# A change to a kernel

A Trainium2 kernel in raw Bass. Each change is traced through the code before it is run; then its result is given, and at the end why.

## The inputs

From the reference program:

~~~python
kernel_name = 'mk_macaron_d2_jaxref_r8_04b47e'
~~~

The reference program's inputs, by name, type and shape:

~~~text
L0_attn_x: float32 [8, 1024, 128]
L0_attn_W_in: float32 [128, 512]
L0_attn_conv_w: float32 [256, 1, 4]
L0_attn_W_x: float32 [256, 32]
L0_attn_W_dt: float32 [16, 256]
L0_attn_b_dt: float32 [256]
L0_attn_W_Bp: float32 [16, 256]
L0_attn_D_param: float32 [256]
L0_attn_W_out: float32 [256, 128]
L0_ffn_ln_w: float32 [128]
L0_ffn_Wg: float32 [128, 8]
L0_ffn_bg: float32 [8]
L0_ffn_W1a: float32 [8, 128, 512]
L0_ffn_b1a: float32 [8, 512]
L0_ffn_W1b: float32 [8, 128, 512]
L0_ffn_b1b: float32 [8, 512]
L0_ffn_W2: float32 [8, 512, 128]
L0_ffn_b2: float32 [8, 128]
L1_attn_in_proj_w: float32 [512, 128]
L1_attn_conv_w: float32 [256, 1, 4]
L1_attn_conv_b: float32 [256]
L1_attn_x_proj_w: float32 [192, 64]
L1_attn_dt_proj_w: float32 [256, 16]
L1_attn_dt_proj_b: float32 [256]
L1_attn_A_log: float32 [256, 16]
L1_attn_Dskip: float32 [256]
L1_attn_out_proj_w: float32 [128, 256]
L1_ffn_router_w: float32 [8, 128]
L1_ffn_w1: float32 [8, 128, 512]
L1_ffn_w2: float32 [8, 512, 128]
~~~

## The kernel

This version passes the check below. Parts that the changes do not touch are left out, as marked.

~~~python
import numpy as np
import concourse.bass as bass
from concourse import mybir
from contextlib import ExitStack, contextmanager
F32 = mybir.dt.float32
BF16 = mybir.dt.bfloat16
I32 = mybir.dt.int32
ALU = mybir.AluOpType
ACT = mybir.ActivationFunctionType
AX = mybir.AxisListType
P = 128
D = 128
SEQS = 8
SEQ = 1024
TOK = SEQS * SEQ
NT = TOK // P
E = 8
# ... lines 18 to 25 left out
GRP = 4
# ... lines 27 to 29 left out
CONV = 4
def wait(eng, sem, value):
    if isinstance(value, int) and value <= 0:
        return
    eng.wait_ge(sem, value)
# ... lines 35 to 46 left out
def at(t, size=1):
    return slice(t * size, (t + 1) * size) if isinstance(t, int) else bass.ds(t * size, size)
# ... lines 49 to 58 left out
def layer_semaphores(nc):
    before = nc.snapshot_sems()
# ... lines 61 to 64 left out
def load_and_constants(nc, c, x_dram):
    with ExitStack() as ctx:
# ... lines 67 to 83 left out
        def _(pool):
            link = chain(pool, pool_step)
            link(nc.gpsimd.memset(c.ident[:, :], 0.0))
            link(nc.gpsimd.affine_select(out=c.ident[:, :], in_=c.ident[:, :], compare_op=ALU.not_equal,
                                         fill=1.0, base=0, pattern=[[-1, P]], channel_multiplier=1))
            link(nc.gpsimd.memset(c.before[:, :], 1.0))
            link(nc.gpsimd.affine_select(out=c.before[:, :], in_=c.before[:, :], compare_op=ALU.is_gt,
                                         fill=0.0, base=0, pattern=[[1, P]], channel_multiplier=-1))
# ... lines 92 to 143 left out
def moe(nc, c, tag, gated, w, gather):
# ... lines 145 to 148 left out
    with ExitStack() as ctx:
        def sb(name, shape, dt=F32):
            return ctx.enter_context(nc.sbuf_tensor(f"{tag}_{name}", shape, dt))
        def sem(name):
            return nc.alloc_semaphore(f"{tag}_{name}")
# ... lines 154 to 157 left out
        weight, get_i = c.weight, c.get_i
# ... lines 159 to 179 left out
        with ExitStack() as rc:
            def rsb(name, shape, dt=F32):
                return rc.enter_context(nc.sbuf_tensor(f"{tag}_{name}", shape, dt))
# ... lines 183 to 210 left out
            tps = [rc.enter_context(nc.psum_tensor(f"{tag}_tps{u}", [P, GRP * P], F32)) for u in range(2)]
            lps = rc.enter_context(nc.psum_tensor(f"{tag}_lps", [P, NT * E], F32))
            pre_ps = rc.enter_context(nc.psum_tensor(f"{tag}_pre", [P, NT * E], F32))
            tot_ps = rc.enter_context(nc.psum_tensor(f"{tag}_tot", [P, NT * E], F32))
            src_ps = rc.enter_context(nc.psum_tensor(f"{tag}_src", [P, ROWS // P], F32))
# ... lines 216 to 218 left out
            def rsem(name):
                return nc.alloc_semaphore(f"{tag}_{name}")
# ... lines 221 to 373 left out
            def _(pe):
                pe.wait_ge(gate_loaded, 48 if gated else 16)
                def turn(g, slot):
                    pe.wait_ge(xs_ready, g * GRP + GRP)
                    wait(pe, copied, g - 1)
                    for k in range(GRP):
                        ins = nc.tensor.transpose(tps[slot % 2][:, at(k, P)], xs[:, slot, k, :], c.ident[:, :])
                    ins.then_inc(transposed, 1)
                def logits(g, slot):
                    pe.wait_ge(copied, g + 1)
                    for k in range(GRP):
                        ins = nc.tensor.matmul(lps[:, at(g * GRP + k, E)], xcT[:, slot % 2, at(k, P)], gate_w[:, :],
# ... lines 386 to 401 left out
                def sort(g, slot, last=False):
# ... lines 403 to 405 left out
                    for j in range(2 * GRP):
                        ins = nc.tensor.matmul(src_ps[:, :], is_low[:, slot, j % 2, j // 2, :], is_high[:, slot, j, :],
# ... lines 408 to 418 left out
            def _(act):
# ... lines 420 to 423 left out
                def scale(g, slot):
# ... lines 425 to 427 left out
                    for k in range(GRP):
                        nc.scalar.activation(xs[:, slot, k:k + 1, :], xc[:, slot % 2, k:k + 1, :], ACT.Copy,
                                             scale=rstd[:, at(g * GRP + k)]).then_inc(xs_ready, 1)
# ... lines 431 to 475 left out
        with ExitStack() as rc:
            def rsb(name, shape, dt=F32):
                return rc.enter_context(nc.sbuf_tensor(f"{tag}_{name}", shape, dt))
            def bank(name):
                return rc.enter_context(nc.psum_tensor(f"{tag}_{name}", [P, 2, BLK], F32))
            def rsem(name):
                return nc.alloc_semaphore(f"{tag}_{name}")
            rows = rsb("rows", [P, 2, 2, D])
# ... lines 484 to 493 left out
            Y_ps = [rc.enter_context(nc.psum_tensor(f"{tag}_Y_ps{u}", [P, 2, D], F32)) for u in range(2)]
# ... lines 495 to 526 left out
            def _(pe):
                def turn(b, slot):
                    pe.wait_ge(rows_loaded[slot], fills(b) * 32 + 32)
                    wait(pe, rowsT_ready, b)
                    for r in range(2):
                        ins = nc.tensor.transpose(T_ps[:, r, 0:P], rows[:, slot, r, :], c.ident[:, :])
                    ins.then_inc(rows_used, 1)
                def up(b, slot, h):
                    for j in range(2):
                        f = 2 * h + j
                        ins = nc.tensor.matmul(A_ps[h][:, j, :], own[:, slot, W1A + f * P:W1A + (f + 1) * P],
                                               rowsT[:, slot, :], start=True, stop=True)
                    ins.then_inc(a_ready, 1)
                    if gated:
                        for j in range(2):
                            f = 2 * h + j
                            ins = nc.tensor.matmul(B_ps[h][:, j, :], own[:, slot, W1B + f * P:W1B + (f + 1) * P],
                                                   rowsT[:, slot, :], start=True, stop=True)
                        ins.then_inc(b_ready, 1)
                def down(b, slot):
# ... lines 547 to 549 left out
                    for r in range(2):
                        for f in range(FC):
                            ins = nc.tensor.matmul(Y_ps[slot][:, r, :], hid[:, slot, f, at(r, P)],
# ... lines 553 to 575 left out
            def _(act):
# ... lines 577 to 580 left out
                def silu(b, slot, h):
                    act.wait_ge(a_ready, b * 2 + h + 1)
                    if gated:
                        wait(act, hid_ready, b * 2 + h - 1)
                        for j in range(2):
                            f = 2 * h + j
                            ins = nc.scalar.activation(act_a[:, h, j, :], A_ps[h][:, j, :], ACT.Silu,
# ... lines 588 to 606 left out
            def _(dve):
# ... lines 608 to 621 left out
                def mul(b, slot, h):
# ... lines 623 to 625 left out
                    for j in range(2):
                        f = 2 * h + j
                        ins = nc.vector.scalar_tensor_tensor(
# ... lines 629 to 679 left out
        with ExitStack() as rc:
            got = rc.enter_context(nc.sbuf_tensor(f"{tag}_got", [P, 2, 2, GRP, D], F32))
            stage_i = rc.enter_context(nc.sbuf_tensor(f"{tag}_stage_g", [P, 2, 2, GRP], I32))
            index_staged = nc.alloc_semaphore(f"{tag}_gindex_staged")
            begun = nc.alloc_semaphore(f"{tag}_get_begun")
            gathered = [nc.alloc_semaphore(f"{tag}_gathered{u}") for u in range(2)]
            added = nc.alloc_semaphore(f"{tag}_added")
# ... lines 687 to 701 left out
            def _(dve):
                def fill(g, slot):
                    wait(dve, gathered[slot], (g // 2) * per)
                    for k in range(2):
                        nc.vector.tensor_copy(stage_i[:, slot, k, :], get_i[k][:, at(g, GRP)]).then_inc(index_staged, 1)
                def add(g, slot, last=False):
# ... lines 708 to 710 left out
                    for k in range(2):
                        for j in range(GRP):
                            t = g * GRP + j
                            nc.vector.scalar_tensor_tensor(
                                out=c.x[:, at(t), :], in0=got[:, slot, k, j, :].unsqueeze(1), scalar=weight[k][:, at(t)],
                                in1=c.x[:, at(t), :], op0=ALU.mult, op1=ALU.add).then_inc(added, 1)
                        if k == 0:
                            dve.wait_ge(added, g * 2 * GRP + GRP)
# ... lines 719 to 726 left out
class Combined:
    TILES = SEQ // P
    LINKS = 7
    def __init__(self, nc, c, tag, sb, got):
        self.nc, self.c, self.got = nc, c, got
        self.mean = sb("mean", [P, NT])
        self.rstd = sb("rstd", [P, NT])
        self.index = sb("got_index", [P, 2, self.TILES], I32)
# ... lines 735 to 738 left out
        def sem(name):
            return nc.alloc_semaphore(f"{tag}_{name}")
        self.index_staged, self.begun, self.gathered = sem("index_staged"), sem("get_begun"), sem("gathered")
        self.added, self.stat_step, self.link_step = sem("added"), sem("stat_step"), sem("stat_link")
        self.var_ready, self.root_ready, self.summed = sem("var_ready"), sem("root_ready"), sem("summed")
    def gather(self, pool, s):
        nc, n = self.nc, self.TILES
        wait(pool, self.added, s * 2 * n)
        for k in range(2):
            nc.gpsimd.tensor_copy(self.index[:, k, :], self.c.get_i[k][:, at(s, n)]).then_inc(self.index_staged, 1)
        pool.wait_ge(self.index_staged, s * 2 + 2)
        pool.sem_inc(self.begun, 1)
        for j in range(n):
            for k in range(2):
                pool.indirect_dma_start(self.got[:, k, j, :], None, self.c.rows_out,
                                        bass.IndirectOffsetOnAxis(self.index[:, k, j:j + 1], 0)
                                        ).then_inc(self.gathered, 16)
    def link(self, dve, s, i, ins):
        ins.then_inc(self.link_step, 1)
        dve.wait_ge(self.link_step, s * self.LINKS + i + 1)
    def add(self, dve, s):
        nc, c, n = self.nc, self.c, self.TILES
        dve.wait_ge(self.gathered, s * (2 * n * 16) + 2 * n * 16)
        for k in range(2):
            for j in range(n):
                t = s * n + j
                nc.vector.scalar_tensor_tensor(
                    out=c.x[:, at(t), :], in0=self.got[:, k, j, :].unsqueeze(1), scalar=c.weight[k][:, at(t)],
                    in1=c.x[:, at(t), :], op0=ALU.mult, op1=ALU.add).then_inc(self.added, 1)
            dve.wait_ge(self.added, s * 2 * n + (k + 1) * n)
        dve.sem_inc(self.summed, 1)
# ... lines 770 to 787 left out
def gated_scan(nc, c, tag, w):
    NS = 16
    HC = SEQ // 512
    PAIR = 2 * NS
    with ExitStack() as ctx:
        def sb(name, shape, dt=F32):
            return ctx.enter_context(nc.sbuf_tensor(f"{tag}_{name}", shape, dt))
        def sem(name):
            return nc.alloc_semaphore(f"{tag}_{name}")
        got = sb("got", [P, 2, SEQ // P, D])
# ... lines 798 to 821 left out
        ROLES = {"turned": (1, 2), "proj": (2, 4 * HC), "low": (1, HC), "wide": (2, 2 * HALVES * HC), "out": (2, 2)}
        ps = {r: [ctx.enter_context(nc.psum_tensor(f"{tag}_{r}{i}", [P, 512], F32)) for i in range(n)]
              for r, (n, _) in ROLES.items()}
        full = {r: [sem(f"{r}{i}_full") for i in range(n)] for r, (n, _) in ROLES.items()}
        free = {r: [sem(f"{r}{i}_free") for i in range(n)] for r, (n, _) in ROLES.items()}
        class Use:
            def __init__(self, role, s, k):
                n, uses = ROLES[role]
                self.before = s * (uses // n) + k // n
                self.ps, self.full, self.free = ps[role][k % n], full[role][k % n], free[role][k % n]
            def fill(self, pe):
                wait(pe, self.free, self.before)
            def read(self, eng):
                eng.wait_ge(self.full, self.before + 1)
            def taken(self, eng):
                eng.wait_ge(self.free, self.before + 1)
# ... lines 838 to 850 left out
        def _(sp):
            def load(dst, src, **kw):
                sp.dma_start(dst, src, **kw).then_inc(loaded, 16)
# ... lines 854 to 859 left out
            sp.wait_ge(cleared, 3)
# ... lines 861 to 884 left out
        def _(pe):
            pe.wait_ge(loaded, LOADS)
            def turn_rows(s):
                for g in range(2):
# ... lines 889 to 891 left out
                    for k in range(GRP):
                        ins = nc.tensor.transpose(use.ps[:, at(k, P)], xn[:, g * GRP + k, :], c.ident[:, :])
                    ins.then_inc(use.full, 1)
            def project_in(s):
                Use("turned", s, 1).taken(pe)
                for m in range(2 * HALVES):
                    for cc in range(HC):
                        use = Use("proj", s, m * HC + cc)
                        use.fill(pe)
                        nc.tensor.matmul(use.ps[:, :], w_in[:, at(m, P)], xnT[:, at(cc, 512)],
                                         start=True, stop=True).then_inc(use.full, 1)
            def middle(s, slot):
                pe.wait_ge(u_ready, s * HALVES + HALVES)
                for cc in range(HC):
                    use = Use("low", s, cc)
                    use.fill(pe)
                    for h in range(HALVES):
                        ins = nc.tensor.matmul(use.ps[0:PAIR, :], w_x[:, h, :], u[slot][:, h, at(cc, 512)],
                                               start=(h == 0), stop=(h == HALVES - 1))
                    ins.then_inc(use.full, 1)
                Use("low", s, HC - 1).taken(pe)
                k = 0
                for wt in (w_dt, w_b):
                    for h in range(HALVES):
                        for cc in range(HC):
# ... lines 917 to 919 left out
                            nc.tensor.matmul(use.ps[:, :], wt[:, at(h, P)], xp[:, at(cc, 512)],
                                             start=True, stop=True).then_inc(use.full, 1)
            def project_out(s):
                pe.wait_ge(y_gated, s * HALVES + HALVES)
                for g in range(2):
                    use = Use("out", s, g)
                    use.fill(pe)
                    for j in range(GRP):
                        for h in range(HALVES):
                            ins = nc.tensor.matmul(use.ps[:, at(j, P)], y[:, h, at(g * GRP + j, P)], w_out[:, h, :],
                                                   start=(h == 0), stop=(h == HALVES - 1))
                    ins.then_inc(use.full, 1)
# ... lines 932 to 944 left out
        def _(act):
            act.wait_ge(loaded, LOADS)
            act.wait_ge(cleared, 1)
            def rows_turned(s):
                for g in range(2):
# ... lines 950 to 954 left out
                    nc.scalar.copy(xnT[:, at(g, 512)], use.ps[:, :]).then_inc(use.free, 1)
            def projected(s, slot):
                wait(act, conv_ready, s * HALVES)
                wait(act, u_ready, s * HALVES)
                for m in range(HALVES):
                    for cc in range(HC):
                        use = Use("proj", s, m * HC + cc)
                        use.read(act)
                        nc.scalar.copy(xpad[:, m, CONV - 1 + cc * 512:CONV - 1 + (cc + 1) * 512], use.ps[:, :]).then_inc(xpad_ready, 1)
                        nc.scalar.activation(conv[:, m, at(cc, 512)], use.ps[:, :], ACT.Copy,
                                             scale=taps[:, m, CONV - 1:CONV]).then_inc(use.free, 1)
                wait(act, y_gated, (s - 1) * HALVES)
                for m in range(HALVES):
                    for cc in range(HC):
                        use = Use("proj", s, (HALVES + m) * HC + cc)
                        use.read(act)
                        nc.scalar.activation(z[slot][:, m, at(cc, 512)], use.ps[:, :], ACT.Silu).then_inc(use.free, 1)
# ... lines 972 to 975 left out
            def middle(s):
                for cc in range(HC):
                    use = Use("low", s, cc)
                    use.read(act)
                    if cc == 0 and not (isinstance(s, int) and s == 0):
                        for k in (2 * HALVES * HC - 2, 2 * HALVES * HC - 1):
                            Use("wide", s - 1, k).read(act)
                    nc.scalar.copy(xp[:, at(cc, 512)], use.ps[0:PAIR, :]).then_inc(use.free, 1)
# ... lines 984 to 1002 left out
        def _(dve):
            dve.wait_ge(loaded, LOADS)
            def normalise(s):
                combined.invert(dve, s)
                if not (isinstance(s, int) and s == 0):
                    Use("turned", s - 1, 1).read(dve)
                for j in range(SEQ // P):
                    t = s * (SEQ // P) + j
                    nc.vector.tensor_scalar(xn[:, j:j + 1, :], c.x[:, at(t), :], mean[:, at(t)], rstd[:, at(t)],
                                            ALU.subtract, ALU.mult).then_inc(xn_ready, 1)
            def convolve(s):
                for m in range(HALVES):
                    for cc in range(HC):
                        Use("proj", s, m * HC + cc).taken(dve)
                    dve.wait_ge(xpad_ready, s * HALVES * HC + (m + 1) * HC)
                    for k in range(CONV - 2, -1, -1):
                        ins = nc.vector.scalar_tensor_tensor(out=conv[:, m, :], in0=xpad[:, m, k:k + SEQ],
                                                             scalar=taps[:, m, k:k + 1], in1=conv[:, m, :],
                                                             op0=ALU.mult, op1=ALU.add)
                        if k > 0:
                            ins.then_inc(conv_step, 1)
                            dve.wait_ge(conv_step, s * 4 + m * 2 + (CONV - 1 - k))
                    ins.then_inc(conv_ready, 1)
            def middle(s, slot):
                wait(dve, scanned, s * HALVES)
                k = 0
                for h in range(HALVES):
                    for cc in range(HC):
                        use = Use("wide", s, k)
                        k += 1
                        use.read(dve)
                        nc.vector.tensor_scalar(keep[:, h, at(cc, 512)], use.ps[:, :], dt_b[:, h:h + 1], 20.0,
                                                ALU.add, ALU.min).then_inc(use.free, 1)
                for h in range(HALVES):
                    for cc in range(HC):
                        use = Use("wide", s, k)
                        k += 1
                        use.read(dve)
                        nc.vector.tensor_tensor(ub[:, h, at(cc, 512)], use.ps[:, :], u[slot][:, h, at(cc, 512)],
                                                ALU.mult).then_inc(use.free, 1)
            def scan(s, slot):
# ... lines 1044 to 1051 left out
                if not (isinstance(s, int) and s == 0):
                    for g in range(2):
                        Use("out", s - 1, g).read(dve)
# ... lines 1055 to 1061 left out
            def add_out(s):
                for g in range(2):
                    use = Use("out", s, g)
                    use.read(dve)
                    t = s * 2 + g
                    nc.vector.tensor_tensor(c.x[:, at(t, GRP), :], c.x[:, at(t, GRP), :],
                                            use.ps[:, :].rearrange("p (j d) -> p j d", j=GRP), ALU.add).then_inc(use.free, 1)
            def turn(s, slot, first, last):
# ... lines 1070 to 1074 left out
                if not last:
                    convolve(s + 1)
                if not first:
                    add_out(s - 1)
# ... lines 1079 to 1083 left out
            convolve(0)
            turns(dve, turn)
            scan(SEQS - 1, 1)
            add_out(SEQS - 1)
def selective_scan(nc, c, tag, w):
    NS = 16
    HC = SEQ // 512
    TILES = SEQ // P
    ALLN = HALVES * NS
    PAIR = 2 * NS
    RING = 3
    STEPS = SEQS * ALLN
    with ExitStack() as ctx:
        def sb(name, shape, dt=F32):
            return ctx.enter_context(nc.sbuf_tensor(f"{tag}_{name}", shape, dt))
        def sem(name):
            return nc.alloc_semaphore(f"{tag}_{name}")
        def ps(name, width):
            return ctx.enter_context(nc.psum_tensor(f"{tag}_{name}", [P, width], F32))
        bc_rows = nc.dram_tensor(f"{tag}_bc_rows", [2, HALVES, 2, 2, NS, SEQ], F32, kind="Internal").ap()
# ... lines 1104 to 1113 left out
        got = sb("got", [P, 2, TILES, D])
        index = sb("index", [P, 2, TILES], I32)
        stats = sb("stats", [P, TILES, 6])
        moments = sb("moments", [P, TILES, 2])
        rstd = sb("rstd", [P, TILES])
        spread = sb("spread", [P, TILES])
        minus_half = sb("minus_half", [P, TILES])
        shift = sb("shift", [P, TILES])
        xn = sb("xn", [P, TILES, D])
        xnT = sb("xnT", [D, CONV - 1 + SEQ])
        u = [sb(f"u{i}", [P, HALVES, SEQ]) for i in range(2)]
        z = sb("z", [P, HALVES, SEQ])
        y = sb("y", [P, HALVES, SEQ])
        xd = sb("xd", [3 * PAIR, HALVES, SEQ])
        delta = [sb(f"delta{i}", [P, HALVES, SEQ]) for i in range(2)]
        du = [sb(f"du{i}", [P, HALVES, SEQ]) for i in range(2)]
        e = sb("e", [P, HALVES, SEQ])
        e1 = sb("e1", [P, HALVES, SEQ])
        taps = e[:, :, :].rearrange("p h t -> p (h t)")[:, 0:CONV * INNER].rearrange("p (k i) -> p k i", k=CONV)
        w_u = e1[:, 0, 0:INNER]
        B_row = [sb(f"B_row{i}", [P, SEQ]) for i in range(RING)]
        C_row = [sb(f"C_row{i}", [P, SEQ]) for i in range(RING)]
        dBu = [sb(f"dBu{i}", [P, SEQ]) for i in range(RING)]
        prod = [sb(f"prod{i}", [P, SEQ]) for i in range(2)]
        dA = [ps(f"dA{i}", SEQ) for i in range(2)]
        y_ps = ps("y_ps", SEQ)
        banks = [ps(f"bank{i}", 512) for i in range(2)]
        loaded, cleared, conv_taps, decay_ready = sem("loaded"), sem("cleared"), sem("conv_taps"), sem("decay_ready")
        index_staged, gathered, added, stat_done = sem("index_staged"), sem("gathered"), sem("added"), sem("stat_done")
# ... lines 1143 to 1145 left out
        B_loaded = [sem(f"B_loaded{i}") for i in range(RING)]
        C_loaded = [sem(f"C_loaded{i}") for i in range(RING)]
        dA_ready, dBu_ready, scanned, prod_ready = sem("dA_ready"), sem("dBu_ready"), sem("scanned"), sem("prod_ready")
        prod_used, y_ready, y_gated = sem("prod_used"), sem("y_ready"), sem("y_gated")
        full = [sem(f"bank{i}_full") for i in range(2)]
        free = [sem(f"bank{i}_free") for i in range(2)]
# ... lines 1152 to 1157 stand in the diff
                order += [("z", s, k) for k in range(HALVES * HC)]
            if t < SEQS:
                order += [("turned", t, g) for g in range(2)]
                for role in ("conv", "xd", "dt"):
                    order += [(role, t, k) for k in range(HALVES * HC)]
        place = {key: i for i, key in enumerate(order)}
        class Use:
            def __init__(self, role, s, k):
# ... lines 1166 to 1173 stand in the diff
                eng.wait_ge(self.free, self.before + 1)
        def windows(step, slot, step_last=False):
            for s in range(-1, SEQS + 1):
                for i in range(ALLN):
                    if 0 <= s < SEQS and not step_last:
                        step(s * ALLN + i)
                    slot(s, s + 1 if s + 1 < SEQS else None, i)
                    if 0 <= s < SEQS and step_last:
                        step(s * ALLN + i)
# ... lines 1183 to 1187 left out
        def _(sp):
            def load(dst, src, **kw):
                sp.dma_start(dst, src, **kw).then_inc(loaded, 16)
# ... lines 1191 to 1193 left out
            load(taps, w["taps"].rearrange("(a k) i -> a k i", a=1).to_broadcast([P, CONV, INNER]))
# ... lines 1195 to 1198 left out
            sp.wait_ge(cleared, 5)
            for h in range(HALVES):
                for j in range(2):
                    head, rows = 2 * h + j, at(j, P // 2)
                    load(w_xd[rows, h, :, j, :], w["w_x"][:, head, :].rearrange("d (k n) -> d k n", k=3))
                    load(w_dt[at(j, NS), h, rows], w["w_dt"][:, head, :])
            def load_B(q):
                if q >= STEPS:
# ... lines 1207 to 1237 stand in the diff
                            load_B(q)
                            load_C(q)
                if s == -1 and i == ALLN - 1:
                    for q in range(RING, RING + 2):
                        load_B(q)
            sp.wait_ge(loaded, LOADS)
            windows(step, slot)
        @block.gpsimd
        def _(pool):
# ... lines 1247 to 1249 left out
            nc.gpsimd.memset(minus_one[:, :], -1.0).then_inc(cleared, 1)
            nc.gpsimd.memset(minus_half[:, :], -0.5).then_inc(cleared, 1)
            def stage_index(t):
                wait(pool, gathered, t * 16 * 2 * TILES)
                for k in range(2):
                    nc.gpsimd.tensor_copy(index[:, k, :], c.get_i[k][:, at(t, TILES)]).then_inc(index_staged, 1)
# ... lines 1256 to 1262 stand in the diff
                pool.wait_ge(spread_ready, t * 2 + 2)
                nc.gpsimd.tensor_tensor(rstd[:, :], spread[:, :], minus_half[:, :], ALU.pow).then_inc(norm_step, 1)
                pool.wait_ge(norm_step, t * 2 + 1)
                nc.gpsimd.tensor_tensor(shift[:, :], shift[:, :], rstd[:, :], ALU.mult).then_inc(norm_step, 1)
            def soften(t, h, i):
                done = t * 4 * HALVES + 4 * h
                if i == 0:
                    pool.wait_ge(soft_act, t * 6 + 6)
                    nc.gpsimd.tensor_tensor(e[:, h, :], e[:, h, :], e1[:, h, :], ALU.subtract).then_inc(soft_pool, 1)
                elif i == 1:
                    pool.wait_ge(soft_pool, done + 1)
                    nc.gpsimd.tensor_tensor(e[:, h, :], e[:, h, :], du[t % 2][:, h, :], ALU.add).then_inc(soft_pool, 1)
                elif i == 2:
                    pool.wait_ge(soft_pool, done + 2)
                    nc.gpsimd.tensor_tensor(delta[t % 2][:, h, :], delta[t % 2][:, h, :], e[:, h, :],
                                            ALU.add).then_inc(soft_pool, 1)
                else:
                    pool.wait_ge(soft_pool, done + 3)
                    pool.wait_ge(u_ready, t + 1)
                    nc.gpsimd.tensor_tensor(du[t % 2][:, h, :], delta[t % 2][:, h, :], u[t % 2][:, h, :],
                                            ALU.mult).then_inc(soft_pool, 1)
            def gate(s, h):
                pool.wait_ge(y_ready, s * HALVES + h + 1)
                pool.wait_ge(z_ready, s + 1)
                nc.gpsimd.tensor_tensor(y[:, h, :], y[:, h, :], z[:, h, :], ALU.mult).then_inc(y_gated, 1)
            def input_of(q):
# ... lines 1289 to 1295 stand in the diff
                                        ALU.mult).then_inc(dBu_ready, 1)
            def step(q):
                input_of(q + 2)
            def slot(s, t, i):
                if s >= 1 and i == 1:
                    gate(s - 1, 1)
                if 0 <= s < SEQS and i == 17:
                    gate(s, 0)
                if t is not None and t + 1 < SEQS:
                    if i == 4:
                        stage_index(t + 1)
                    if 5 <= i < 5 + 2 * TILES:
# ... lines 1308 to 1317 stand in the diff
            pool.wait_ge(cleared, 5)
            stage_index(0)
            for i in range(2 * TILES):
                gather(0, i)
            windows(step, slot)
        @block.tensor
        def _(pe):
            def reduce(q):
# ... lines 1326 to 1329 left out
                for cc in range(HC):
                    ins = nc.tensor.matmul(y_ps[:, at(cc, 512)], c.ident[:, :], prod[q % 2][:, at(cc, 512)],
                                           start=(n == 0), stop=(n == NS - 1))
                ins.then_inc(prod_used, 1)
            def project_out(s, g, part):
                use = Use("out", s, g)
                if part == 0:
                    pe.wait_ge(y_gated, s * HALVES + HALVES)
                    use.fill(pe)
                for j in range(2 * part, 2 * part + 2):
                    for h in range(HALVES):
                        ins = nc.tensor.matmul(use.ps[:, at(j, P)], y[:, h, at(g * GRP + j, P)], w_out[:, h, :],
                                               start=(h == 0), stop=(h == HALVES - 1))
                if part == 1:
                    ins.then_inc(use.full, 1)
            def project_z(s, k):
                use = Use("z", s, k)
                use.fill(pe)
                nc.tensor.matmul(use.ps[:, :], w_z[:, at(k // HC, P)], xnT[:, CONV - 1 + k % HC * 512:CONV - 1 + (k % HC + 1) * 512],
                                 start=True, stop=True).then_inc(use.full, 1)
            def turn_rows(t, g):
                use = Use("turned", t, g)
                pe.wait_ge(xn_ready, t * TILES + (g + 1) * GRP)
                use.fill(pe)
                for k in range(GRP):
                    ins = nc.tensor.transpose(use.ps[:, at(k, P)], xn[:, g * GRP + k, :], c.ident[:, :])
                ins.then_inc(use.full, 1)
            def convolve(t, k, part):
                use = Use("conv", t, k)
                m, cc = k // HC, k % HC
                if part == 0:
                    for g in range(2):
                        Use("turned", t, g).taken(pe)
                    use.fill(pe)
                for tap in range(2 * part, 2 * part + 2):
                    ins = nc.tensor.matmul(use.ps[:, :], w_conv[:, tap, at(m, P)], xnT[:, cc * 512 + tap:cc * 512 + tap + 512],
                                           start=(tap == 0), stop=(tap == CONV - 1))
                if part == 1:
                    ins.then_inc(use.full, 1)
            def project_x(t, k):
# ... lines 1370 to 1372 left out
                use.fill(pe)
                nc.tensor.matmul(use.ps[0:3 * PAIR, :], w_xd[:, h, :, :, :].rearrange("p k j n -> p (k j n)"),
                                 u[t % 2][:, h, at(cc, 512)], start=True, stop=True).then_inc(use.full, 1)
            def project_dt(t, k):
                use = Use("dt", t, k)
                h, cc = k // HC, k % HC
                Use("xd", t, k).taken(pe)
                use.fill(pe)
# ... lines 1381 to 1402 stand in the diff
            pe.wait_ge(conv_taps, CONV)
            windows(reduce, slot, step_last=True)
        @block.scalar
        def _(act):
            def decay_of(q):
                if q >= STEPS:
                    return
                s, (h, n) = q // ALLN, half_of(q)
                act.wait_ge(soft_pool, s * 4 * HALVES + 4 * h + 3)
# ... lines 1412 to 1417 stand in the diff
                    Use("turned", t - 1, 1).read(act)
                for j in range(TILES):
                    nc.scalar.activation(xn[:, j:j + 1, :], c.x[:, at(t * TILES + j), :], ACT.Identity,
                                         scale=rstd[:, j:j + 1], bias=shift[:, j:j + 1]).then_inc(xn_ready, 1)
            def rows_turned(t, g):
                use = Use("turned", t, g)
                use.read(act)
                nc.scalar.copy(xnT[:, CONV - 1 + g * 512:CONV - 1 + (g + 1) * 512], use.ps[:, :]).then_inc(use.free, 1)
            def convolved(t, k):
                use = Use("conv", t, k)
                use.read(act)
                wait(act, y_ready, (t - 1) * HALVES)
                nc.scalar.activation(u[t % 2][:, k // HC, at(k % HC, 512)], use.ps[:, :], ACT.Identity,
                                     bias=conv_b[:, k // HC:k // HC + 1]).then_inc(use.free, 1)
            def gate_copy(s, k):
                use = Use("z", s, k)
                use.read(act)
                wait(act, y_gated, s * HALVES)
                nc.scalar.copy(z[:, k // HC, at(k % HC, 512)], use.ps[:, :]).then_inc(use.free, 1)
# ... lines 1437 to 1444 left out
            def x_projected(t, k):
                use = Use("xd", t, k)
                use.read(act)
                if t > 0:
                    last = Use("dt", t - 1, HALVES * HC - 1)
                    last.read(act)
                    act.wait_ge(bc_stored, t * 32)
                nc.scalar.copy(xd[:, k // HC, at(k % HC, 512)], use.ps[0:3 * PAIR, :]).then_inc(use.free, 1)
            def dt_projected(t, k):
                use = Use("dt", t, k)
                use.read(act)
                h, cc = k // HC, k % HC
                wait(act, soft_pool, t * 4 * HALVES)
                wait(act, dA_ready, (t - 1) * ALLN)
                nc.scalar.activation(e[:, h, at(cc, 512)], use.ps[:, :], ACT.Abs, bias=dt_b[:, h:h + 1]).then_inc(abs_done, 1)
                nc.scalar.activation(delta[t % 2][:, h, at(cc, 512)], use.ps[:, :], ACT.Relu,
                                     bias=dt_b[:, h:h + 1]).then_inc(use.free, 1)
            def exponent(t, h):
                act.wait_ge(abs_done, t * 4 + h * 2 + 2)
                nc.scalar.activation(e[:, h, :], e[:, h, :], ACT.Exp, scale=-1.0).then_inc(soft_act, 1)
                act.wait_ge(soft_act, t * 6 + h * 2 + 1)
                nc.scalar.activation(e1[:, h, :], e[:, h, :], ACT.Identity, bias=1.0).then_inc(soft_act, 1)
            def logarithm(t):
                act.wait_ge(soft_act, t * 6 + 4)
                wait(act, dBu_ready, (t - 1) * ALLN)
                nc.scalar.activation(du[t % 2][:, :, :], e1[:, :, :], ACT.Ln).then_inc(soft_act, 1)
                act.wait_ge(soft_act, t * 6 + 5)
                for k in (2, 3):
                    Use("dt", t, k).taken(act)
                nc.scalar.activation(e1[:, :, :], e1[:, :, :], ACT.Identity, bias=minus_one[:, :]).then_inc(soft_act, 1)
            def step(q):
# ... lines 1476 to 1506 stand in the diff
            act.wait_ge(loaded, LOADS)
            act.wait_ge(cleared, 5)
            nc.scalar.activation(decay[:, :, :], decay[:, :, :], ACT.Exp).then_inc(decay_ready, 1)
            act.wait_ge(decay_ready, 1)
            nc.scalar.mul(decay[:, :, :], decay[:, :, :], -1.0).then_inc(decay_ready, 1)
            act.wait_ge(decay_ready, 2)
# ... lines 1513 to 1530 stand in the diff
                dve.wait_ge(stat_done, (t + 1) * TILES)
                wait(dve, xn_ready, t * TILES)
                for j in range(TILES):
                    nc.vector.bn_aggr(moments[:, j, :], stats[:, j, :]).then_inc(moments_done, 1)
                dve.wait_ge(moments_done, (t + 1) * TILES)
                nc.vector.tensor_scalar(spread[:, :], moments[:, :, 1], LN_EPS, None, ALU.add).then_inc(spread_ready, 1)
                nc.vector.tensor_scalar(shift[:, :], moments[:, :, 0], -1.0, None, ALU.mult).then_inc(spread_ready, 1)
            def add_out(s, g):
                use = Use("out", s, g)
                use.read(dve)
                rows = at(s * 2 + g, GRP)
                nc.vector.tensor_tensor(c.x[:, rows, :], c.x[:, rows, :],
                                        use.ps[:, :].rearrange("p (j d) -> p j d", j=GRP), ALU.add).then_inc(use.free, 1)
            def finish(s, h):
                dve.wait_ge(prod_used, s * ALLN + h * NS + NS)
                if s > 0:
                    for g in range(2):
                        Use("out", s - 1, g).read(dve)
                nc.vector.scalar_tensor_tensor(out=y[:, h, :], in0=u[s % 2][:, h, :], scalar=d_skip[:, h:h + 1],
                                               in1=y_ps[:, :], op0=ALU.mult, op1=ALU.add).then_inc(y_ready, 1)
            def step(q):
                h, n = half_of(q)
                dve.wait_ge(dA_ready, q + 1)
                dve.wait_ge(dBu_ready, q + 1)
                nc.vector.tensor_tensor_scan(dA[q % 2][:, :], dA[q % 2][:, :], dBu[q % RING][:, :], 0.0,
                                             ALU.mult, ALU.add).then_inc(scanned, 1)
# ... lines 1557 to 1563 stand in the diff
            def slot(s, t, i):
# ... lines 1565 to 1579 stand in the diff
            windows(step, slot)
def store_result(nc, c, out):
    with ExitStack() as ctx:
        stored = nc.alloc_semaphore("stored")
        block = ctx.enter_context(nc.Block())
        o_v = out.rearrange("b s d -> (b s) d").rearrange("(j p) d -> p j d", p=P)
        @block.sync
        def _(sp):
            for q in range(4):
                sp.dma_start(o_v[:, at(q, NT // 4), :], c.x[:, at(q, NT // 4), :]).then_inc(stored, 16)
            sp.wait_ge(stored, 64)
def program(nc, a, out, stages=range(6)):
    with ExitStack() as ctx:
        def sb(name, shape, dt=F32):
            return ctx.enter_context(nc.sbuf_tensor(name, shape, dt))
# ... lines 1595 to 1597 left out
        c.before = sb("before", [P, P], BF16)
        c.ones_bf = sb("ones_bf", [P, P], BF16)
        c.ones_f = sb("ones_f", [P, NT])
        c.weight = [sb(f"weight{k}", [P, NT]) for k in range(2)]
# ... lines 1602 to 1652 left out
def kernel(**inputs):
# ... lines 1654 to 1659 left out
    out = nc.dram_tensor("out_x", (SEQS, SEQ, D), F32, kind="ExternalOutput").ap()
# ... lines 1661 to 1663 left out
~~~

## The check

Each version is built for the chip and then run in the instruction-level simulator with its race detector on. The run must end, and the outputs must be finite and agree with the reference within bounds. A version can fail by a data race, a semaphore race, a deadlock, NaN or inf, wrong values, a read of memory that it has not written, or a refusal by the build. The simulator fills memory that was never written with NaN and refuses most reads of bytes that still belong to an earlier tile.

## Change 1, to the kernel above

~~~diff
--- before.py
+++ after.py
@@ -1152,6 +1152,8 @@
         order = []
         for s in range(-1, SEQS + 1):
             t = s + 1
+            if t < SEQS:
+                order += [("sum", t, k) for k in range(4)]
             if s >= 1:
                 order += [("out", s - 1, g) for g in range(2)]
             if 0 <= s < SEQS:
@@ -1166,8 +1168,8 @@
                 i = place[role, s, k]
                 self.before = i // 2
                 self.ps, self.full, self.free = banks[i % 2], full[i % 2], free[i % 2]
-            def fill(self, pe):
-                wait(pe, self.free, self.before)
+            def fill(self, eng):
+                wait(eng, self.free, self.before)
             def read(self, eng):
                 eng.wait_ge(self.full, self.before + 1)
             def taken(self, eng):
@@ -1207,31 +1209,29 @@
                     return
                 h, n = half_of(q)
                 wait(sp, dBu_ready, q - RING + 1)
-                for j in range(2):
-                    sp.dma_start(B_row[q % RING][at(j, P // 2), :],
-                                 bc_rows[q // ALLN % 2, h, 0, j, n:n + 1, :].to_broadcast([P // 2, SEQ])
-                                 ).then_inc(B_loaded[q % RING], 16)
+                sp.dma_start(B_row[q % RING][:, :],
+                             bc_rows[q // ALLN % 2, h, 0, :, n, :].unsqueeze(1).to_broadcast([2, P // 2, SEQ])
+                             ).then_inc(B_loaded[q % RING], 16)
             def load_C(q):
                 if q >= STEPS:
                     return
                 h, n = half_of(q)
                 wait(sp, prod_ready, q - RING + 1)
-                for j in range(2):
-                    sp.dma_start(C_row[q % RING][at(j, P // 2), :],
-                                 bc_rows[q // ALLN % 2, h, 1, j, n:n + 1, :].to_broadcast([P // 2, SEQ])
-                                 ).then_inc(C_loaded[q % RING], 16)
+                sp.dma_start(C_row[q % RING][:, :],
+                             bc_rows[q // ALLN % 2, h, 1, :, n, :].unsqueeze(1).to_broadcast([2, P // 2, SEQ])
+                             ).then_inc(C_loaded[q % RING], 16)
             def step(q):
                 load_B(q + RING + 2)
                 load_C(q + RING)
             def slot(s, t, i):
-                if t is not None and i == 22:
+                if t is not None and i == 23:
                     for k in (2, 3):
                         Use("xd", t, k).taken(sp)
                     wait(sp, prod_ready, (t - 1) * ALLN)
                     for h in range(HALVES):
                         sp.dma_start(bc_rows[t % 2, h, :, :, :, :].rearrange("k j n t -> (k j n) t"),
                                      xd[PAIR:3 * PAIR, h, :]).then_inc(bc_stored, 16)
-                if t is not None and i == 25:
+                if t is not None and i == 26:
                     sp.wait_ge(bc_stored, t * 32 + 32)
                     if t == 0:
                         for q in range(RING):
@@ -1256,7 +1256,8 @@
                 pool.wait_ge(index_staged, t * 2 + 2)
             def gather(t, i):
                 k, j = i // TILES, i % TILES
-                wait(pool, added, (t - 1) * 2 * TILES + i + 1)
+                if t > 0:
+                    Use("sum", t - 1, 3).read(pool)
                 pool.indirect_dma_start(got[:, k, j, :], None, c.rows_out,
                                         bass.IndirectOffsetOnAxis(index[:, k, j:j + 1], 0)).then_inc(gathered, 16)
             def take_root(t):
@@ -1289,7 +1290,7 @@
                 if q >= STEPS:
                     return
                 s, (h, n) = q // ALLN, half_of(q)
-                pool.wait_ge(B_loaded[q % RING], (q // RING + 1) * 32)
+                pool.wait_ge(B_loaded[q % RING], (q // RING + 1) * 16)
                 pool.wait_ge(soft_pool, s * 4 * HALVES + 4 * h + 4)
                 wait(pool, scanned, q - RING + 1)
                 nc.gpsimd.tensor_tensor(dBu[q % RING][:, :], du[s % 2][:, h, :], B_row[q % RING][:, :],
@@ -1308,10 +1309,10 @@
                         gather(t + 1, i - 5)
                 if t is not None and i == 7:
                     take_root(t)
-                if 0 <= s < SEQS and i in (0, 2):
-                    soften(s, 1, 2 + i // 2)
-                if t is not None and i >= ALLN - 6:
-                    soften(t, (i - (ALLN - 6)) // 4, (i - (ALLN - 6)) % 4)
+                if 0 <= s < SEQS and i in (0, 2, 3):
+                    soften(s, 1, (0, 2, 3).index(i) + 1)
+                if t is not None and i >= ALLN - 5:
+                    soften(t, (i - (ALLN - 5)) // 4, (i - (ALLN - 5)) % 4)
                 if s == -1 and i == ALLN - 1:
                     input_of(0)
                     input_of(1)
@@ -1381,22 +1382,22 @@
                 nc.tensor.matmul(use.ps[:, :], w_dt[:, h, :], xd[0:PAIR, h, at(cc, 512)],
                                  start=True, stop=True).then_inc(use.full, 1)
             def slot(s, t, i):
-                if s >= 1 and 3 <= i < 7:
-                    project_out(s - 1, (i - 3) // 2, (i - 3) % 2)
-                if 0 <= s < SEQS and 7 <= i < 9:
-                    for k in range(2 * (i - 7), 2 * (i - 7) + 2):
+                if s >= 1 and 4 <= i < 8:
+                    project_out(s - 1, (i - 4) // 2, (i - 4) % 2)
+                if 0 <= s < SEQS and 8 <= i < 10:
+                    for k in range(2 * (i - 8), 2 * (i - 8) + 2):
                         project_z(s, k)
                 if t is not None:
-                    if i == 9:
+                    if i == 10:
                         for g in range(2):
                             turn_rows(t, g)
-                    if 10 <= i < 18:
-                        convolve(t, (i - 10) // 2, (i - 10) % 2)
-                    if 19 <= i < 21:
-                        for k in range(2 * (i - 19), 2 * (i - 19) + 2):
+                    if 11 <= i < 19:
+                        convolve(t, (i - 11) // 2, (i - 11) % 2)
+                    if 20 <= i < 22:
+                        for k in range(2 * (i - 20), 2 * (i - 20) + 2):
                             project_x(t, k)
-                    if 21 <= i < 23:
-                        for k in range(2 * (i - 21), 2 * (i - 21) + 2):
+                    if 22 <= i < 24:
+                        for k in range(2 * (i - 22), 2 * (i - 22) + 2):
                             project_dt(t, k)
             pe.wait_ge(loaded, LOADS)
             pe.wait_ge(cleared, 5)
@@ -1412,6 +1413,16 @@
                 wait(act, prod_ready, q - 1)
                 nc.scalar.activation(dA[q % 2][:, :], delta[s % 2][:, h, :], ACT.Exp,
                                      scale=decay[:, h, n:n + 1]).then_inc(dA_ready, 1)
+            def scaled_rows(t, i):
+                k, g = i % 2, i // 2
+                use = Use("sum", t, i)
+                act.wait_ge(gathered, (t + 1) * 2 * TILES * 16)
+                use.fill(act)
+                for j in range(GRP):
+                    row = t * TILES + g * GRP + j
+                    ins = nc.scalar.activation(use.ps[:, at(j, P)], got[:, k, g * GRP + j, :], ACT.Copy,
+                                               scale=c.weight[k][:, at(row)])
+                ins.then_inc(use.full, 1)
             def normalise(t):
                 act.wait_ge(norm_step, t * 2 + 2)
                 if t > 0:
@@ -1476,31 +1487,33 @@
                 decay_of(q + 1)
             def slot(s, t, i):
                 if t is not None:
-                    if i == 8:
+                    if i < 4:
+                        scaled_rows(t, i)
+                    if i == 9:
                         normalise(t)
                 if 0 <= s < SEQS:
-                    if 7 <= i < 9:
-                        for k in range(2 * (i - 7), 2 * (i - 7) + 2):
+                    if 8 <= i < 10:
+                        for k in range(2 * (i - 8), 2 * (i - 8) + 2):
                             gate_copy(s, k)
-                    if i == 14:
+                    if i == 15:
                         silu_z(s)
                 if t is not None:
-                    if i == 9:
+                    if i == 10:
                         for g in range(2):
                             rows_turned(t, g)
-                    if 10 <= i < 18 and i % 2 == 1:
-                        convolved(t, (i - 10) // 2)
-                    if i == 18:
+                    if 11 <= i < 19 and i % 2 == 0:
+                        convolved(t, (i - 11) // 2)
+                    if i == 19:
                         silu_u(t)
-                    if 19 <= i < 21:
-                        for k in range(2 * (i - 19), 2 * (i - 19) + 2):
+                    if 20 <= i < 22:
+                        for k in range(2 * (i - 20), 2 * (i - 20) + 2):
                             x_projected(t, k)
-                    if 21 <= i < 23:
-                        for k in range(2 * (i - 21), 2 * (i - 21) + 2):
+                    if 22 <= i < 24:
+                        for k in range(2 * (i - 22), 2 * (i - 22) + 2):
                             dt_projected(t, k)
-                    if 23 <= i < 25:
-                        exponent(t, i - 23)
-                    if i == 25:
+                    if 24 <= i < 26:
+                        exponent(t, i - 24)
+                    if i == 26:
                         logarithm(t)
                 if s == -1 and i == ALLN - 1:
                     decay_of(0)
@@ -1513,18 +1526,17 @@
             windows(step, slot)
         @block.vector
         def _(dve):
-            def combine(t, i):
-                k = i // TILES
-                j = i % TILES
-                dve.wait_ge(gathered, (t * 2 * TILES + 2 * TILES) * 16)
-                if k == 1:
-                    dve.wait_ge(added, t * 2 * TILES + j + 1)
-                row = t * TILES + j
-                nc.vector.scalar_tensor_tensor(
-                    out=c.x[:, at(row), :], in0=got[:, k, j, :].unsqueeze(1), scalar=c.weight[k][:, at(row)],
-                    in1=c.x[:, at(row), :], op0=ALU.mult, op1=ALU.add).then_inc(added, 1)
+            def combine(t, k):
+                use = Use("sum", t, k)
+                use.read(dve)
+                wait(dve, added, t * 4 + k)
+                rows = at(t * 2 + k // 2, GRP)
+                nc.vector.tensor_tensor(c.x[:, rows, :], c.x[:, rows, :],
+                                        use.ps[:, :].rearrange("p (j d) -> p j d", j=GRP), ALU.add).then_inc(added, 1)
+                dve.wait_ge(added, t * 4 + k + 1)
+                dve.sem_inc(use.free, 1)
             def statistics(t):
-                dve.wait_ge(added, (t + 1) * 2 * TILES)
+                dve.wait_ge(added, (t + 1) * 4)
                 for j in range(TILES):
                     nc.vector.bn_stats(stats[:, j:j + 1, :], c.x[:, at(t * TILES + j), :]).then_inc(stat_done, 1)
             def scales(t):
@@ -1557,7 +1569,7 @@
                 if n == 0 and q > 0:
                     finish((q - 1) // ALLN, half_of(q - 1)[0])
                 dve.wait_ge(scanned, q + 1)
-                dve.wait_ge(C_loaded[q % RING], (q // RING + 1) * 32)
+                dve.wait_ge(C_loaded[q % RING], (q // RING + 1) * 16)
                 wait(dve, prod_used, q - 1)
                 nc.vector.tensor_tensor(prod[q % 2][:, :], dA[q % 2][:, :], C_row[q % RING][:, :],
                                         ALU.mult).then_inc(prod_ready, 1)
@@ -1565,15 +1577,14 @@
                 if s == SEQS and i == 0:
                     finish(SEQS - 1, HALVES - 1)
                 if t is not None:
-                    if i < 4:
-                        for k in range(4 * i, 4 * i + 4):
-                            combine(t, k)
-                    if i == 4:
+                    if 1 <= i < 5:
+                        combine(t, i - 1)
+                    if i == 5:
                         statistics(t)
                     if i == 6:
                         scales(t)
-                if s >= 1 and i in (5, 8):
-                    add_out(s - 1, (5, 8).index(i))
+                if s >= 1 and i in (6, 9):
+                    add_out(s - 1, (6, 9).index(i))
             dve.wait_ge(loaded, LOADS)
             for tap in range(CONV):
                 nc.vector.tensor_tensor(w_conv[:, tap, :], w_u, taps[:, tap, :], ALU.mult).then_inc(conv_taps, 1)
~~~

### Trace

1. Hunks in order.
- `order`: four `("sum", t, k)` entries open the list of each window with `t < SEQS`, before `out`; touches `banks`, `full`, `free`.
- `fill(self, eng)`: rename only.
- `load_B`/`load_C`: two 64-partition DMAs become one over 128 partitions, +16 instead of +32; the `sp` slots move from 22/25 to 23/26.
- `gather`: the wait on `added` becomes a `full` wait on sum `t-1, 3`.
- `input_of`: `B_loaded` scaled by 16.
- Pool `slot`: `soften` moves from slots 26..31 plus 0, 2 to slots 27..31 plus 0, 2, 3.
- PE `slot`: every index moves one later.
- ACT: new `scaled_rows` in slots 0..3, other indices one later.
- DVE: `combine` adds a PSUM bank to four rows of `c.x`; `added` counts 4 per `t`; `C_loaded` scaled by 16; `add_out` at 6 and 9.

2. Bank order. Each role's count per window is even: sum 4, out 2, z 4, turned 2, conv/xd/dt 4 each (slots use k up to 3, and `for k in (2, 3)` names the last pair). First window, `s = -1`, `t = 0`: sums at places 0..3, banks 0,1,0,1, `before` 0,0,1,1; turned at 4, 5 with `before` 2. For sum 2, ACT waits `free[0] >= 1`, given by `dve.sem_inc(use.free, 1)` after combine 0. PE fills turned 0 only at `free[0] >= 2`. Does letting both ACT and PE increment `full` make a semaphore race? Each fill waits for the previous reader's `free`, and that reader waited for the previous `full`, so increments of one bank are serial. Closed.

3. `sem_inc` is a sequencer instruction, and by the Trainium skill's PSUM page it may fire before earlier engine work completes. Here `dve.wait_ge(added, t * 4 + k + 1)` stands before it, and `added` is on the `tensor_tensor` itself. For t = 0: added 1, 2, 3, 4; `statistics(0)` waits for 4. For t = 7: combines reach 29..32; statistics waits for 32. Closed by that wait.

4. `scaled_rows(t, i)`: k = i % 2, g = i // 2; rows t*8 + g*4 + j. `combine(t, k)` uses `at(t * 2 + k // 2, GRP)`, which is rows t*8 + (k//2)*4 onward. For t = 1, i = 3: rows 12..15 on both sides, weights of expert choice 1. The output is fp32, 4*128 = 512 columns, one bank; ScalarE may write PSUM with 4-byte dtypes and VectorE takes one PSUM input. Legal.

5. `got` reuse. `gather(t+1, ..)` from slot 5 waits for sum `t, 3`, whose increment is on the last ACT instruction of the fourth group. The Trainium skill's PSUM page calls the ScalarE queue strict FIFO; groups 0..2 are in front of it, and moreover sum 2 waited for combine 0 and sum 3 for combine 1. The wait `gathered >= (t+1)*256` is for all sixteen gathers of that `t`, and no later gather can have started. Closed.

6. Row DMAs. `bc_rows[.., h, 0, :, n, :]` is [2, 1024]; `unsqueeze(1)` and broadcast give [2, 64, 1024], against the destination [128, 1024]. Element counts agree at 131072, and row p takes j = p // 64, as before. The partition walk on the SBUF side is dim 0 alone. One DMA gives +16, matching `(q // RING + 1) * 16` on both readers. Whether the builder insists on equal shapes is not settled by printed lines; the Trainium skill does not say. This stays open as a smaller risk.

7. Pool `soften` against `input_of`. `windows(step, slot)` on Pool uses the default `step_last=False`, so for each i `step(s * ALLN + i)` runs before `slot(.., i)`. ALLN is 32 (two halves of NS = 16). `step(q)` calls `input_of(q + 2)`, which waits `pool.wait_ge(soft_pool, s * 4 * HALVES + 4 * h + 4)` for the window of q + 2.
Before the change: `i >= ALLN - 6` put `soften(t, 0, 0..3)` in slots 26, 27, 28, 29.
After: `i >= ALLN - 5` puts them in 27, 28, 29, 30, and `soften(t, 1, 0)` in 31.

8. First trips. Window s = -1: no steps; slots 27..30 raise `soft_pool` to 4, slot 31 to 5, then `input_of(0)` needs 4. Passes. Window s = 0: slots 0, 2, 3 do `soften(0, 1, 1..3)`, reaching 8. A middle step, i = 14, calls `input_of(16)`, with h = 1, needing 8: met.

9. End of window s = 0. Slots 27, 28, 29 do `soften(1, 0, 0)`, `(1, 0, 1)`, `(1, 0, 2)`: `soft_pool` reaches 11. At i = 30 comes first `step(30)`, so `input_of(32)`: s = 32 // 32 = 1, h = 0, needing 1*8 + 0 + 4 = 12. The twelfth increment is on `soften(1, 0, 3)`, issued by slot 30, after that step on the same Pool stream. Can another engine supply it? Every printed increment of `soft_pool` is in `soften`, and the passing totals of 4 per half match those exactly. Does the mapping of `half_of`, left out, matter? `finish` fires at n == 0 with `h * NS + NS`, which shows sixteen consecutive steps per half, so q = 32 is h = 0. Even were h = 1, the need would be higher. In the old numbering the count at that step was already 12, so the wait was met. Pool thus waits for its own later instruction.

10. Spread of the stop. DVE's `step(32)` needs `dBu_ready >= 33`, ACT's later waits follow, and nothing else reaches Pool. No schedule avoids it, since Pool's program order is fixed.

11. Remaining shifts. `sp` at 23 needs xd taken, produced by ACT at 20, 21; bc at 26 follows. ACT `logarithm` at 26 precedes `soften` at 27. `add_out` at 6, 9 follows project_out at 4..7. PE's index moves match ACT's one for one: 8..9, 10, 11..18, 20..21, 22..23. No further order fault.

12. Weighing. The shared banks, the sum path and the DMA counts hold; the broadcast's shape is the only open build question. The certain fault is Pool's step 30 of window 0, waiting for `soft_pool` 12 with 11 reached and the twelfth behind it. The forecast is a deadlock.

Verdict before the run: it deadlocks (chance of passing: 3 in 100).

### Result

The version deadlocked.

~~~text
DeadlockException: Deadlock detected!
simulate(): machine quiescent with 8 timeline(s) still parked — deadlock:
  Core 0: PL waits for an instruction of its own.
  The program has branches, so an instruction said to be still to come may never run.
  Core 0: PL is stuck at I-11440 (EventSemaphore, just before kernel.py:1296): s1_soft_pool (Sem120) is 11 and must be >= 12. PL I-11444 (TensorTensor, kernel.py:1283) would add 1, but comes 3 instructions after this wait, on the same engine; 52 more instructions would add to it.
  Core 0: ACT is stuck at I-14689 (Activation, kernel.py:1414): s1_prod_ready (Sem130) is 32 and must be >= 33. DVE I-16397 (TensorTensor, kernel.py:1574) would add 1, but comes 3 instructions after I-16391, where DVE is stuck; 223 more instructions would add to it.
  Core 0: DVE is stuck at I-16391 (TensorScalarPtr, kernel.py:1567): s1_dBu_ready (Sem128) is 32 and must be >= 33. PL I-11441 (TensorTensor, kernel.py:1296) would add 1, but comes 1 instruction after I-11440, where PL is stuck; 223 more instructions would add to it.
  Core 0: SP is stuck at I-10160 (DMACopy, kernel.py:1212): s1_dBu_ready (Sem128) is 32 and must be >= 33. PL I-11441 (TensorTensor, kernel.py:1296) would add 1, but comes 1 instruction after I-11440, where PL is stuck; 223 more instructions would add to it.
  Core 0: PE is stuck at I-13102 (EventSemaphore, just before kernel.py:1332): s1_y_ready (Sem132) is 1 and must be >= 2. DVE I-16393 (TensorScalarPtr, kernel.py:1561)
~~~

## Trying a fix

Step 9 found it: PL's `s1_soft_pool` is 11, must be 12, before line 1296, and the missing increment is its own I-11444. `ALLN - 5` set it off. The fourth `soften` of half 0 must precede step 30; issuing it in slot 29 keeps the later start.

~~~diff
--- before.py
+++ after.py
@@ -1312,6 +1312,8 @@
                 if 0 <= s < SEQS and i in (0, 2, 3):
                     soften(s, 1, (0, 2, 3).index(i) + 1)
-                if t is not None and i >= ALLN - 5:
+                if t is not None and i >= ALLN - 5 and i != ALLN - 2:
                     soften(t, (i - (ALLN - 5)) // 4, (i - (ALLN - 5)) % 4)
+                    if i == ALLN - 3:
+                        soften(t, 0, 3)
                 if s == -1 and i == ALLN - 1:
                     input_of(0)
~~~

Slots 27, 28 and 29 now issue all four `soften` calls of half 0, so `soft_pool` is 12 before `step(30)` needs it. Slot 31 still gives 13, and slots 0, 2, 3 reach 16. The waits of the added call are on earlier increments and `u_ready` from about slot 19. The remaining risk is a fault hidden behind window 0, such as the shared banks when `out` first joins them; their order holds on recount. Chance of passing: 88 in 100.

The patched version passed the check.

The patched version passes, so the wait in step 30 is met and the check finds no second fault behind it; it was not run on a chip. The patch cures the fault: an earlier slot now supplies the twelfth increment. It gives up the spacing of one `soften` per slot, with two in slot 29 and none in slot 30. The forecast's "`u_ready` from about slot 19" rests on the body of `silu_u`, which is left out.

## Why change 1 failed

The rule is program order against the required count, and it comes from the code: an engine's wait is never met when an increment that it needs can come only from a later instruction of its own stream. Before the change `ALLN - 6` put `soften(t, 0, 3)` in slot 29, ahead of step 30. A chip would hang too: every printed increment of `soft_pool` is Pool's own, and the Trainium skill's page on debugging hangs lists unsatisfiable semaphore waits as a cause (not run).

The trace in hindsight. The forecast of a deadlock was right, and steps 7 to 9 decided it. Step 9 rests on `half_of`, which is left out, but infers it from `finish` and adds that h = 1 would only raise the need, to 16. Step 6 left open how the builder takes the [2, 64, 1024] source against a [128, 1024] destination: the build accepted it, since the simulation ran to step 30, and the patched version passed with those DMAs in place. That pass also agrees with steps 2 to 5 and 11 on the shared banks, the `sum` path and the shifted slots, as far as the simulator goes; no run tested those hunks alone.

To carry over. When slots of a software pipeline are shifted on an engine that waits on its own semaphore, recount at the window boundary what the look-ahead step (here `input_of(q + 2)`, run before the slot) needs against what earlier slots have already issued.
